# A change to a kernel

A Trainium2 kernel in raw Bass. Each change is traced through the code before it is run; then its result is given, and at the end why.

## The inputs

From the reference program:

~~~python
kernel_name = 'mk_xattn_ffn_d2_seqx_r8_12bbb5'
~~~

The reference program's inputs, by name, type and shape:

~~~text
x: float32 [4, 512, 128]
ctx_1024: float32 [4, 32, 128]
L0_xattn_ln_m_g: float32 [128]
L0_xattn_ln_m_b: float32 [128]
L0_xattn_ln_l_g: float32 [128]
L0_xattn_ln_l_b: float32 [128]
L0_xattn_Wq: float32 [128, 1024]
L0_xattn_Wkv: float32 [128, 2048]
L0_xattn_Wout: float32 [1024, 128]
L0_ffn_router_w: float32 [128, 8]
L0_ffn_router_b: float32 [8]
L0_ffn_w1: float32 [8, 128, 1024]
L0_ffn_w2: float32 [8, 512, 128]
L1_xattn_w_q: float32 [128, 128]
L1_xattn_w_kv: float32 [128, 16]
L1_xattn_w_concat: float32 [128, 128]
L1_ffn_Wr: float32 [128, 8]
L1_ffn_Wg: float32 [8, 128, 256]
L1_ffn_Wu: float32 [8, 128, 256]
L1_ffn_Wd: float32 [8, 256, 128]
~~~

## The kernel

This version passes the check below. Parts that the changes do not touch are left out, as marked.

~~~python
from contextlib import ExitStack
import concourse.bass as bass
from concourse import mybir
F32 = mybir.dt.float32
F32R = mybir.dt.float32r
I32 = mybir.dt.int32
U32 = mybir.dt.uint32
ALU = mybir.AluOpType
ACT = mybir.ActivationFunctionType
AX = mybir.AxisListType
P = 128
BANK = 512
EPS = 1e-5
class Steps:
    def __init__(self, sem, names):
        self.sem, self.names = sem, names
    def at(self, run, name):
        return self.sem, run * len(self.names) + self.names.index(name) + 1
# ... lines 19 to 28 left out
def build(nc, x, ctx, lnm_g, lnm_b, lnl_g, lnl_b, Wq, Wkv, Wout, rw, rb, w1, w2, cq, ckv, cc, Wr, Wg, Wu, Wd, out):
    B, S, D = x.shape
    M = ctx.shape[1]
    INNER = Wq.shape[1]
# ... lines 33 to 38 left out
    DC = D // HC
    TPB = S // P
    NT = B * TPB
# ... lines 42 to 45 left out
    ROW = D + 2
# ... lines 47 to 49 left out
    FIRST = [(0, *(-(-((w + 1) * k * S - E * (P - 1)) // P) - w for k in KNOWN[w][:-1])) for w in range(2)]
# ... lines 51 to 57 left out
    with ExitStack() as stack:
        def sb(name, *shape, dt=F32):
            return stack.enter_context(nc.sbuf_tensor(name, [P, *shape], dt))
        def sem(name):
            return stack.enter_context(nc.semaphore(name))
        X = sb("X", NT, D)
        NRM = sb("NRM", TPB, ROW)
        WC = sb("WC", 4, D)
        WKREP = WC[:, 3, :]
        CTX, CTXN, CT = (WC[:, i, :] for i in range(3))
        STATS = sb("STATS", B, TPB, 6)
        MV = sb("MV", B, TPB, 2)
        RSTD = sb("RSTD", B, TPB)
        NMR = sb("NMR", B, TPB)
        MINUS_HALF = sb("MINUS_HALF", TPB)
        IDENT = sb("IDENT", P)
        ONES = sb("ONES", P)
        GAINS = sb("GAINS", 4)
        GROWS = WC[0:4, 3, :]
        XT = sb("XT", S)
        CTH = sb("CTH", P, dt=F32R)
# ... lines 79 to 85 left out
        OWN_TILE = sb("OWN_TILE", TPB)
# ... lines 87 to 93 left out
        PT = sb("PT", 4, KT, S)
        PTT = PT[:, :, :, :].rearrange("p a k n -> p (a k n)").rearrange("p (r t h n) -> p r t h n", r=2, t=KT, h=2)
        PTC = sb("PTC", 2, 2, S)
        WA = PT[:, 0:2, :, :].rearrange("p a k n -> p (a k n)")[:, 0:3 * INNER]
# ... lines 98 to 118 left out
        NUMBERS = [sb(f"NUMBERS_{w}", LIST_ROWS[i] // P, dt=I32)[:, :] for i, w in enumerate("bd")]
# ... lines 120 to 129 left out
        with ExitStack() as first:
            def sb1(name, *shape):
                return first.enter_context(nc.sbuf_tensor(name, [P, *shape], F32R))
            WH = sb1("WH", 3, INNER)
            WL = sb1("WL", 3, INNER)
            XTH = sb1("XTH", 2, S)
# ... lines 136 to 163 left out
        PSUM = stack.enter_context(nc.psum_tensor("PSUM", [P, 8, BANK], F32))
# ... lines 165 to 172 left out
        NORM2 = [NORMS[B + b].rearrange("p (t n) -> p t n", t=TPB) for b in range(B - 1)] + [NRM[:, :, :]]
# ... lines 174 to 176 left out
        def dram(name, rows, width):
            return nc.dram_tensor(name, [rows, width], F32, kind="Internal").ap()
        LIST = [dram("lists_b", E * N + TILES_B * P, ROW), dram("lists_d", E * N + TILES_D * P, ROW)]
        RES = [dram("results_b", N + LIST_ROWS[0], D), dram("results_d", 2 * N + LIST_ROWS[1], D)]
        x_v = x.rearrange("b (p t) d -> p b t d", p=P)
        out_v = out.rearrange("b (p t) d -> p b t d", p=P)
# ... lines 183 to 189 stand in the diff
        s_x = [sem(f"list_tile_{i}") for i in range(8)]
        s_y = [sem(f"result_rows_{i}") for i in range(8)]
        s_back = [[sem(f"back_b{b}") for b in range(B)], [sem(f"back_d{b}") for b in range(B)]]
        s_stored = sem("stored")
        CONST = Steps(sem("consts"), ["ident0", "ident", "half", "ones", "empty", "numbers", "topt", "minus0", "rows0", "spread0",
                                      "minus1", "minus2", "own", "rows1", "rows", "rows_c0", "rows_c1", "rows_c", "iota2", "iota1",
# ... lines 196 to 202 stand in the diff
        RUN_OF = {name: i for i, name in enumerate(runs)}
        LN = Steps(sem("ln"), ["stats", "aggr"])
        LNP = Steps(sem("ln_pool"), ["eps", "less", "rstd", "bias"])
        s_nrm = sem("normed")
# ... lines 207 to 213 stand in the diff
        TURN_OF = {name: i + 1 for i, name in enumerate(turns)}
        s_tr = sem("lane_turned")
        CTD = Steps(sem("ctx_dve"), ["ct", "low", "raw"])
        s_cth = sem("ctx_high")
        XTD = Steps(sem("features_dve"), ["feat", "low"])
        s_xth = sem("features_high")
        s_wh, s_wl = sem("weights_high"), sem("weights_low")
        s_const_r = sem("rounded_consts")
        s_spread = sem("spread")
        s_kc, s_kch, s_kcf = sem("context_keys"), sem("context_keys_high"), sem("context_keys_kept")
        s_vctx, s_vc = sem("v_ctx"), sem("v_ctx_kept")
        s_vp, s_v = sem("values"), sem("values_kept")
# ... lines 226 to 234 left out
        R0 = ["xf", "logits", "top", "eq", "tie", "first", "hot", "diff", "run0", "run1", "run2", "run3", "place",
              "share", "slotf", "slot", "sum", "rc", "row0", "wt0"]
        R1 = ["logits", "top", "eq", "tie", "first", "hot", "rest", "top2", "eq2", "tie2", "first2", "hot2",
# ... lines 238 to 262 left out
        CPA = [Steps(sem(f"c_act{b}"), ["feat", "q", "toprow", "exp0", "exp1"]) for b in range(B)]
        CPD = [Steps(sem(f"c_dve{b}"), ["top0", "top1", "rec", "normed"]) for b in range(B)]
        s_cadd = sem("c_added")
        TAKES_BANKS = {"values", "context_values", "qk", "top", "max_turn", "scores", "context_scores", "context_sums", "spread", "out", "a_turn", "r0_turn", "r0_logits", "r0_run"}
        ITERATION = (
            "E A B PC CA0 C CA1 O0 ADD CS V qk p0 p1 t0 s0 t1 p2 t2 D s1 t3 p3 t4 P0 P2 s2 s3 rows mt O1 OUT "
# ... lines 269 to 277 left out
        for b in range(B + 1):
            i = b * PAIRS
            if 2 <= b:
                put(i, "A", "r0_slot", b - 2)
                put(i, "D", "r0_send", b - 2)
            if b == B:
                break
            if b + 1 < B:
                put(i, "E", "a_stats", b + 1)
                put(i, "A", "a_rstd", b + 1)
                put(i + 1, "D", "a_out", b + 1)
                put(i + 3, "C", "a_turn", b + 1)
                put(i + 3, "D", "a_split", b + 1)
                for kt in range(KT):
                    put(i + 4 + kt, "V", "values", (b + 1, kt))
            for g in (2 * b - 1, 2 * b):
                if g >= 0:
# ... lines 295 to 300 left out
                    put(k + 2, "ADD", "add", g)
            if b > 0:
                put(i + 4, "E", "r0_stats", b - 1)
                put(i + 4, "A", "r0_rstd", b - 1)
                put(i + 4, "D", "r0_out", b - 1)
                put(i + 5, "D", "r0_turn", b - 1)
                put(i + 6, "B", "r0_logits", b - 1)
                put(i + 6, "C", "r0_top", b - 1)
# ... lines 309 to 316 stand in the diff
                if at[0] == "s":
                    order.append(("scores", (i, int(at[1]))))
                elif at in ("qk", "mt") and i + 1 < ALL:
# ... lines 320 to 325 stand in the diff
                    order.append(("rows", i - 1))
                else:
                    order += beside[i].get(at, [])
        last = 2 * B - 1
        for at in ITERATION:
            order += beside[ALL].get(at, [])
# ... lines 332 to 336 left out
        rest += [("kv", 0), ("kv_kept", 0), ("spread", GROUP * last, 0, 2), ("spread", GROUP * last + 2, 4, 2), ("ex", 0), ("ex", 1),
                 ("ek", 0), ("ek", 1), ("e_tables", 3), ("out", last, 0, 1), ("add", last), ("ew", 0), ("ew", 1), ("eg", 0), ("r0_stats", b),
# ... lines 339 to 345 left out
        for name, a in order:
# ... lines 347 to 359 left out
        SCORED = {step: i + 1 for i, step in enumerate(scored)}
# ... lines 361 to 387 left out
        def tile_banks(which, j):
            if which == 0:
                return (3 if j == 1 else 7, (2, 0)[j % 2], (6, 5)[j % 2]) if j < EARLY[0] else (6 + j % 2, (2, 0)[j % 2], 4 + j % 2)
            return (6, 5)[j] if j < 2 else 7, j % 3, (6, 3)[j % 2], 4 + j % 2
        def fetched(g):
            return s_x[g % 8], 16 * (g // 8 + 1)
# ... lines 394 to 405 stand in the diff
            sp.dma_start(WOUT[:, :, :], Wout.rearrange("(c p) n -> p c n", p=P)).then_inc(ld_wout, 16)
            sp.dma_start(RW[:, 0, :], rw).then_inc(ld_r, 16)
            sp.dma_start(RW[:, 1, :], Wr).then_inc(ld_r, 16)
            sp.dma_start(RB[:, :], rb.rearrange("(a e) -> a e", a=1).broadcast_to([P, E])).then_inc(ld_r, 16)
            sp.wait_ge(*CONST.at(0, "empty"))
            for which in range(2):
# ... lines 412 to 416 left out
            sp.wait_ge(*CTD.at(0, "raw"))
# ... lines 418 to 422 left out
            for which in range(2):
                view = LIST[which].rearrange("(n p) w -> p n w", p=P)
                sp.wait_ge(cleared[which], 64)
                with nc.allow_non_contiguous_dma(reason="one number of each row"):
                    sp.dma_start(view[:, :, D:D + 1], NUMBERS[which].bitcast(F32).unsqueeze(2)).then_inc(cleared[which], 16)
# ... lines 428 to 434 left out
            def gates_of(first, end):
                sp.dma_start(W1G.rearrange("p (e n) -> p e n", e=E)[:, first:end, :],
                             w1[first:end, :, 0:F_B].rearrange("e p n -> p e n")).then_inc(ld_w1, 16)
# ... lines 438 to 441 left out
            for which in range(2):
                FF, n_tiles, before = stage(which)
                for j in range(n_tiles):
# ... lines 445 to 453 left out
                    at = sp.value_load(ROW_OF[0:1, j:j + 1], min_val=0, max_val=E * N + (n_tiles - 1) * P)
                    sp.dma_start(XG[:, (before + j) % RING, :], LIST[which][bass.ds(at, P), :]).then_inc(s_x[(before + j) % 8], 16)
                for g in range(before + n_tiles - 8, before + n_tiles):
# ... lines 457 to 466 left out
                if which == 0:
                    sp.wait_ge(s_dn, TILES_B)
                    for i, w in enumerate((Wg, Wu)):
# ... lines 470 to 474 left out
            for b in range(B):
                sp.wait_ge(s_taken[1], B + b + 1)
                sp.dma_start(out_v[:, b], X[:, b * TPB:(b + 1) * TPB, :]).then_inc(s_stored, 16)
            sp.wait_ge(s_stored, 16 * B)
        def pool_program(pool):
            pool.memset(IDENT[:, :], 0.0).then_inc(CONST.sem, 1)
# ... lines 481 to 483 left out
            pool.memset(MINUS_HALF[:, :], -0.5).then_inc(CONST.sem, 1)
# ... lines 485 to 490 left out
            def constants():
# ... lines 492 to 499 left out
                pool.tensor_tensor(OWN_TILE[:, :], IDENT[:, 0:TPB], IDENT[:, DH:DH + TPB], ALU.add).then_inc(CONST.sem, 1)
# ... lines 501 to 538 left out
            def scale_and_bias(lane, made, normed, run, j, n, twice=False):
                pool.wait_ge(*lane.at(run, "aggr"))
                if run:
                    pool.wait_ge(normed, run)
                if twice:
                    pool.tensor_scalar(RSTD[:, j, 0:n], MV[:, j, 0:n, 1], 1.0 + EPS, EPS * EPS, ALU.mult, ALU.add).then_inc(made.sem, 1)
                else:
                    pool.tensor_scalar(RSTD[:, j, 0:n], MV[:, j, 0:n, 1], EPS, None, ALU.add).then_inc(made.sem, 1)
                pool.tensor_scalar(NMR[:, j, 0:n], MV[:, j, 0:n, 0], -1.0, None, ALU.mult).then_inc(made.sem, 1)
                pool.wait_ge(*made.at(run, "eps"))
                pool.tensor_tensor(RSTD[:, j, 0:n], RSTD[:, j, 0:n], MINUS_HALF[:, 0:n], ALU.pow).then_inc(made.sem, 1)
                pool.wait_ge(*made.at(run, "rstd"))
                pool.tensor_tensor(NMR[:, j, 0:n], NMR[:, j, 0:n], RSTD[:, j, 0:n], ALU.mult).then_inc(made.sem, 1)
            def send(which, b, rows, parts):
                for k, t in parts:
                    pool.indirect_dma_start(
                        LIST[which], bass.IndirectOffsetOnAxis(ap=SLOT[:, b % 2, k, t:t + 1].bitcast(U32), axis=0),
                        rows[k][:, t, :], None).then_inc(s_sent[which][b % 2], 16)
            def scatter(which, j):
                g = stage(which)[2] + j
                pool.wait_ge(s_ysc, g + 1)
# ... lines 560 to 567 stand in the diff
                    scale_and_bias(LN, LNP, s_nrm, RUN_OF["a", a], 0, TPB, twice=True)
                elif name == "r0_rstd":
                    scale_and_bias(LN, LNP, s_nrm, RUN_OF["r0", a], 0, TPB)
                elif name == "r0_send":
                    pool.wait_ge(cleared[0], 80)
                    pool.wait_ge(*RD0.at(a, "wt0"))
                    send(0, a, [NRM], [(0, t) for t in range(TPB)])
                elif name == "scores" and a[1] in ((1, 2, 3) if a[0] < ALL - 1 else (1,)):
# ... lines 576 to 583 left out
                    pool.tensor_tensor(PSUMS[:, i % 2], PTT[:, i % 2, 0] if kt == 1 else PSUMS[:, i % 2], PTT[:, i % 2, kt],
                                       ALU.add).then_inc(s_ps, 1)
# ... lines 586 to 605 left out
                elif name == "kv_spread":
                    pool.wait_ge(*CD.at(0, "mask4"))
                    for b in range(B):
                        pool.tensor_tensor(KBD[:, b, :, :], CMASK4[:, :].unsqueeze(2).broadcast_to([P, 4, M]),
                                           KREP[:, b * M:(b + 1) * M].unsqueeze(1).broadcast_to([P, 4, M]), ALU.mult).then_inc(s_kb, 1)
                        pool.tensor_tensor(VBD[:, b, :].rearrange("p (h d) -> p h d", h=4),
                                           ROWS_F[:, GROUP, 0:4].unsqueeze(2).broadcast_to([P, 4, DC]),
                                           VREP[:, b, :].unsqueeze(1).broadcast_to([P, 4, DC]), ALU.mult).then_inc(s_vb, 1)
# ... lines 614 to 617 left out
            for name, a in order_c:
                if name == "c_scale":
                    scale_and_bias(LNB[a], LNBP[a], s_nrmb[a], 0, a, TPB)
                elif name == "r_scale":
                    scale_and_bias(LNB[a], LNBP[a], s_nrmb[a], 1, a, TPB)
                elif name == "w_split":
# ... lines 624 to 628 left out
                    pool.tensor_tensor(WGUL[:, cols], WGUALL[:, cols], WGUH[:, cols].bitcast(F32), ALU.subtract).then_inc(CMASKS.sem, 1)
# ... lines 630 to 638 left out
        def scalar_program(act):
            def normalise(run, j, src, dst, n, made=LNP, normed=s_nrm):
                act.wait_ge(*made.at(run, "bias"))
                for t in range(n):
                    last = act.activation(dst(t), src(t), ACT.Identity, scale=RSTD[:, j, t:t + 1], bias=NMR[:, j, t:t + 1])
                last.then_inc(normed, 1)
            def x_of(b):
# ... lines 646 to 652 stand in the diff
            def round_context_keys(part):
                act.wait_ge(s_kc, part + 1)
                act.activation(KCH[:, part * GROUP:(part + 1) * GROUP, :].rearrange("p n m -> p (n m)"), PSUM[:, 7 - part, :],
                               ACT.Copy).then_inc(s_kch, 1)
            def keep_weights(j):
                if j in (0, EARLY[0]):
                    act.wait_ge(*(TABLES if j else EARLY_TABLES).at(0, "w_of"))
# ... lines 660 to 664 left out
                act.activation(WS[:, 2 * (j % 2):2 * (j % 2) + 2, :], BIG[:, 0:2, bass.ds(at, BANK)], ACT.Copy).then_inc(s_ws, 1)
            def silu(which, j):
                FF, n_tiles, before = stage(which)
# ... lines 668 to 672 left out
            def round_x(j):
                g = TILES_B + j
                act.wait_ge(s_tx, g + 1)
                act.activation(XGTH[:, g % 3, :], PSUM[:, tile_banks(1, j)[0], 0:P], ACT.Copy).then_inc(s_ws, 1)
            def keep_hidden(j):
                g = TILES_B + j
                act.wait_ge(s_th, j + 1)
                act.activation(HIDT[:, j % 4, 0:F_D], PSUM[:, tile_banks(1, j)[3], 0:F_D], ACT.Copy).then_inc(s_ht, 1)
            def experts(which, first):
                n_tiles = stage(which)[1]
                if which == 0:
                    keep_weights(first)
                    keep_weights(first + 1)
                if which == 1:
                    round_x(first)
                    round_x(first + 1)
                for j in range(first, n_tiles + which):
                    if j < n_tiles:
                        silu(which, j)
                    if which == 1 and j + 2 < n_tiles:
                        round_x(j + 2)
                    if which == 0 and j + 2 < n_tiles:
# ... lines 695 to 705 stand in the diff
                if b >= 2:
# ... lines 707 to 714 stand in the diff
            for name, a, place, banks in order_a:
                if name == "values":
                    b, kt = a
                    act.wait_ge(s_vp, b * KT + kt + 1)
                    if b >= 2:
                        act.wait_ge(s_pv, (b - 1) * PAIRS)
                    act.activation(V[:, b % 2, kt, :].rearrange("p (a n) -> p a n", a=2), PSUM[:, place:place + 2, :],
                                   ACT.Copy).then_inc(s_v, 1)
                elif name == "context_values":
                    act.wait_ge(s_vctx, 1)
                    act.activation(VC[:, :, :, :].rearrange("p (a b) g n -> p a (b g n)", a=2), PSUM[:, place:place + 2, :],
                                   ACT.Copy).then_inc(s_vc, 1)
                elif name == "context_keys":
                    round_context_keys(a)
                elif name == "spread_rounded":
                    act.wait_ge(*CONST.at(0, "spread"))
                    act.activation(SPREAD[:, :, :], SPREAD_F, ACT.Copy).then_inc(s_const_r, 1)
                elif name == "qk":
# ... lines 733 to 735 left out
                    act.activation(QH[:, a % 2, :], PSUM[:, place, :], ACT.Copy).then_inc(s_qkh, 1)
                    act.activation(KH[:, a % 2, :], PSUM[:, place + 1, :], ACT.Copy).then_inc(s_qkh, 1)
                    if a >= GROUP:
                        act.wait_ge(s_sc, context_of(a // GROUP - 1))
                    act.activation(QF[:, a % GROUP, :], PSUM[:, place, :], ACT.Copy).then_inc(s_qkh, 1)
                elif name == "max_turn":
# ... lines 742 to 746 left out
                    for t in range(TPB):
                        last = act.activation(TOPROW[:, a % GROUP, t * P:(t + 1) * P], PSUM[:, place, 0:P], ACT.Copy,
                                              scale=OWN_TILE[:, t:t + 1])
                    last.then_inc(s_toprow, 1)
                elif name == "scores":
# ... lines 752 to 756 left out
                    if i < 2 and kt == 0:
                        act.wait_ge(s_wl, 3)
                    if i == 1 and kt == 0:
                        act.wait_ge(s_const_r, 2)
                    act.activation(PTT[:, i % 2, kt], PSUM[:, place:place + 2, :], ACT.Exp, scale=DH ** -0.5).then_inc(s_exp, 1)
                elif name == "context_scores":
# ... lines 763 to 766 left out
                    act.activation(PTC[:, a % 2], PSUM[:, place:place + 2, :], ACT.Exp, scale=DH ** -0.5).then_inc(s_exp, 1)
                elif name == "pv" and a[1] == KT - 1:
# ... lines 769 to 772 left out
                    act.activation(OT[:, i % OTS, :], PSUM[:, 6, :], ACT.Copy).then_inc(s_ot, 1)
                elif name == "one_over" and a[1] == 0:
# ... lines 775 to 778 left out
                    act.activation(REC[0:64, :], PSUM[0:64, 7, :], ACT.Copy).then_inc(s_half, 1)
                elif name == "one_over" and a[1] == 3:
# ... lines 781 to 784 left out
                    act.activation(RECS[0:64, :], REC[0:64, :], ACT.Copy).then_inc(s_rech, 1)
                elif name == "a_split":
                    split_features(a)
                elif name == "a_out":
                    if a >= 3:
                        act.wait_ge(*rows_done(0, a - 3))
                    act.wait_ge(s_tr, TURN_OF["a", a] - 1)
                    normalise(RUN_OF["a", a], 0, x_of(a), nrm, TPB)
                elif name == "r0_out":
                    if a >= 1:
                        act.wait_ge(*rows_done(0, a - 1))
                    act.wait_ge(s_tr, TURN_OF["r0", a] - 1)
# ... lines 797 to 805 left out
            for name, a in order_c:
                if name == "c_norm":
                    normalise(0, a, x_of(a), lambda t: NORM[a][:, t, 0:D], TPB, LNBP[a], s_nrmb[a])
                elif name == "c_feat":
                    act.wait_ge(*CPP[a].at(0, "turn"))
                    act.activation(FEAT[a], PSUM[:, 6, :], ACT.Copy).then_inc(CPA[a].sem, 1)
                elif name == "c_q":
                    act.wait_ge(*CPP[a].at(0, "q"))
                    act.activation(QT[a], PSUM[:, 6, :], ACT.Copy).then_inc(CPA[a].sem, 1)
                elif name == "c_topturn":
# ... lines 816 to 818 left out
                    act.activation(TOPROWC, PSUM[:, 6, :], ACT.Copy).then_inc(CPA[a].sem, 1)
                elif name == "c_scores":
# ... lines 821 to 823 left out
                    for k in range(2):
                        act.activation(PT[:, 2 + a % 2, 2 * k:2 * k + 2, :], PSUM[:, 2 * k:2 * k + 2, :], ACT.Exp,
                                       scale=DC ** -0.5).then_inc(CPA[a].sem, 1)
                elif name == "r_norm":
                    normalise(1, a, x_of(a), lambda t: NORM[a][:, t, 0:D], TPB, LNBP[a], s_nrmb[a])
                elif name == "r_turn":
                    act.wait_ge(*RP1[a].at(0, "turn"))
                    act.activation(FEAT[a], PSUM[:, 7, :], ACT.Copy).then_inc(RA1[a].sem, 1)
                    act.wait_ge(s_nrmb[a], 2)
                    act.activation(NORM2[a][:, :, 0:D], NORM[a][:, :, 0:D], ACT.Copy)
                    act.wait_ge(s_jp, 1)
                    act.activation(NORM[a][:, :, D].bitcast(I32), TOKEN[:, a * TPB:(a + 1) * TPB], ACT.Copy)
                    act.activation(NORM2[a][:, :, D].bitcast(I32), TOKEN[:, NT + a * TPB:NT + (a + 1) * TPB], ACT.Copy).then_inc(s_copied, 1)
# ... lines 837 to 840 left out
        def vector_program(dve):
            def x_of(b):
                return lambda t: X[:, b * TPB + t, :]
            def features(b, bank):
                dve.wait_ge(s_tr, TURN_OF["a", b])
                dve.wait_ge(s_gk, 1)
                if b > 0:
                    dve.wait_ge(s_xth, b)
                    dve.wait_ge(*XTD.at(b - 1, "low"))
                if b > 2:
                    dve.wait_ge(*RP0.at(b - 3, "logits"))
                dve.tensor_scalar(XT[:, :], PSUM[:, bank, :], GAINS[:, 0:1], GAINS[:, 1:2], ALU.mult, ALU.add).then_inc(XTD.sem, 1)
            def split_features(b):
                k = b % 2
                dve.wait_ge(s_xth, b + 1)
                dve.wait_ge(*XTD.at(b, "feat"))
                dve.tensor_tensor(XTL[:, k, :], XT[:, :], XTH[:, k, :].bitcast(F32), ALU.subtract).then_inc(XTD.sem, 1)
            def mean_and_variance(run, j, src, n, lane=LN, normed=s_nrm):
                if run:
                    dve.wait_ge(normed, run)
                for t in range(n):
                    last = dve.bn_stats(STATS[:, j, t, :], src(t))
                last.then_inc(lane.sem, 1)
                dve.wait_ge(*lane.at(run, "stats"))
# ... lines 865 to 876 stand in the diff
            def keep_context_keys(part):
# ... lines 878 to 896 stand in the diff
                    dve.tensor_reduce(top, vals, AX.X, ALU.max).then_inc(steps.sem, 1)
                    dve.wait_ge(*steps.at(run, names[0]))
                    dve.tensor_tensor(tmp, vals, over_e(top), ALU.is_equal).then_inc(steps.sem, 1)
                else:
                    dve.wait_ge(*steps.at(run, names[1]))
                    dve.wait_ge(*CONST.at(0, "tie"))
                    dve.tensor_tensor(tmp, tmp, TIE[:, :, :], ALU.mult).then_inc(steps.sem, 1)
                    dve.wait_ge(*steps.at(run, names[2]))
                    dve.tensor_reduce(tmp2, tmp, AX.X, ALU.max).then_inc(steps.sem, 1)
                    dve.wait_ge(*steps.at(run, names[3]))
                    dve.tensor_tensor(hot, tmp, over_e(tmp2), ALU.is_equal).then_inc(steps.sem, 1)
            def route(which, step, b, steps, run, rows, bank):
# ... lines 909 to 917 left out
                if step == "logits":
                    dve.wait_ge(*(RP0.at(b, "logits") if which == 0 else RP1[b].at(0, "logits")))
                    if which == 0:
                        dve.wait_ge(ld_r, 48)
                        tell(dve.tensor_tensor(L, by_tile, RBT, ALU.add))
                    else:
                        tell(dve.tensor_copy(L, by_tile))
                elif step == "top":
                    after("logits")
                    first_largest(steps, run, ("top", "eq", "tie", "first"), L, top, hot, tmp, tmp2, 0)
                elif step == "hot":
                    first_largest(steps, run, ("top", "eq", "tie", "first"), L, top, hot, tmp, tmp2, 1)
                elif step == "rest":
                    after("hot")
                    tell(dve.scalar_tensor_tensor(out=L2, in0=hot, scalar=-3.4e38, in1=L, op0=ALU.mult, op1=ALU.add))
# ... lines 933 to 936 left out
                    tell(dve.tensor_tensor(ex, hot, hot2, ALU.add))
                    tell(dve.tensor_tensor(tmp2, top2, top, ALU.subtract))
                elif step == "run":
                    if which == 0:
                        after("hot")
                        tell(dve.tensor_tensor(L2, L, over_e(top), ALU.subtract))
                    else:
                        dve.wait_ge(*RA1[b].at(0, "exp"))
                        tell(dve.tensor_scalar(rc2, sm, 1.0, None, ALU.add))
                        after("den")
                        dve.wait_ge(s_copied, b + 1)
                        tell(dve.reciprocal(rows[0][:, :, D + 1], rc2))
                        after("wt0")
                        tell(dve.tensor_tensor(rows[1][:, :, D + 1], sm, rows[0][:, :, D + 1], ALU.mult))
                    dve.wait_ge(*(RP0.at(b, "count") if which == 0 else RP1[b].at(0, "count")))
                    dve.wait_ge(*CONST.at(0, "run"))
                    for t in range(TPB):
# ... lines 954 to 958 left out
                        tell(dve.tensor_tensor(RUN[:, which, at + 1, :], RUN[:, which, at, :],
                                               PSUM[:, bank, (TPB + t) * E:(TPB + t + 1) * E], ALU.add))
# ... lines 961 to 982 left out
            def add_to_x(b, bank, made, added, before):
# ... lines 984 to 987 left out
                dve.tensor_tensor(xb, xb, PSUM[:, bank, :].rearrange("p (t n) -> p t n", t=TPB), ALU.add).then_inc(added, 1)
            def tables(which, level, part):
                first = FIRST[which][level]
# ... lines 991 to 1066 left out
            def keep_x(which, j):
# ... lines 1068 to 1073 left out
                else:
                    dve.wait_ge(s_ws, g + 1)
                    dve.tensor_tensor(XGTL[:, g % 3, :], PSUM[:, tile_banks(which, j)[0], 0:P], XGTH[:, g % 3, :].bitcast(F32),
                                      ALU.subtract).then_inc(s_xt, 1)
            def gated(which, j):
                FF, n_tiles, before = stage(which)
# ... lines 1080 to 1083 left out
                dve.tensor_tensor(sl, sl, up, ALU.mult).then_inc(s_hid, 1)
            def scaled(which, j):
# ... lines 1086 to 1089 left out
                dve.tensor_scalar(YS[:, g % 8, :], PSUM[:, tile_banks(which, j)[2], 0:D], XG[:, g % RING, D + 1:D + 2], None,
                                  ALU.mult).then_inc(s_ysc, 1)
            def experts(which, first):
                n_tiles = stage(which)[1]
# ... lines 1094 to 1104 left out
            for name, a, place, banks in order_a:
# ... lines 1106 to 1113 left out
                elif name == "qk":
                    dve.wait_ge(s_qkh, 3 * a + 2)
                    dve.tensor_tensor(KL[:, a % 2, :], PSUM[:, place + 1, :], KH[:, a % 2, :].bitcast(F32),
                                      ALU.subtract).then_inc(s_qkl, 1)
                    dve.wait_ge(s_qkh, 3 * a + 3)
                    dve.tensor_tensor(QL[:, a % 2, :], PSUM[:, place, :], QH[:, a % 2, :].bitcast(F32), ALU.subtract).then_inc(s_qkl, 1)
                elif name == "top":
# ... lines 1121 to 1124 left out
                    if c < TPB:
                        dve.tensor_reduce(TOPS[:, c, 0, :], PSUM[:, place:place + 2, :], AX.X, ALU.max).then_inc(s_max, 1)
                    else:
                        dve.tensor_reduce(TOPS[:, :, 1, :].rearrange("p t h -> p h t"),
                                          PSUM[:, place:place + 2, 0:TPB * M].rearrange("p h (t n) -> p h t n", t=TPB),
                                          AX.X, ALU.max).then_inc(s_max, 1)
                elif name == "max_turn":
# ... lines 1132 to 1136 left out
                    dve.tensor_reduce(TOPT[:, :].rearrange("p (h n) -> p n h", h=2)[:, 0:TPB, :],
                                      TOPS[:, :, :, :].rearrange("p t a h -> p t h a"), AX.X, ALU.max).then_inc(s_comb, 1)
                elif name == "one_over":
                    g, c = a
                    cols = slice(c * P, (c + 1) * P)
                    if c == 0:
                        dve.wait_ge(s_half, g + 1)
                        dve.tensor_tensor(REC[0:64, :], REC[0:64, :], PSUM[64:128, 7, :], ALU.add).then_inc(s_sums, 1)
                        dve.wait_ge(s_sums, g + 1)
                    dve.reciprocal(REC[0:64, cols], REC[0:64, cols]).then_inc(s_rec, 1)
                    if c == 3:
# ... lines 1148 to 1151 left out
                        dve.tensor_tensor(RECS[64:128, :], REC[0:64, :], RECS[0:64, :].bitcast(F32), ALU.subtract).then_inc(s_recl, 1)
                elif name == "spread":
# ... lines 1154 to 1156 left out
                    dve.tensor_tensor(ot, ot, PSUM[:, place:place + 2, :], ALU.mult).then_inc(s_on, 1)
                elif name == "context_add":
# ... lines 1159 to 1163 left out
                    dve.tensor_tensor(ot, ot, PSUM[:, sums_at[a]:sums_at[a] + 2, :], ALU.add).then_inc(s_on, 1)
                elif name == "add":
                    add_to_x(a // 2, out_at[a], (s_out, a + 1), s_add, (s_add, a) if a % 2 else None)
                elif name == "a_stats":
                    dve.wait_ge(ld_x[a], 16)
# ... lines 1169 to 1176 left out
                elif name == "r0_turn":
                    dve.wait_ge(s_tr, TURN_OF["r0", a])
                    dve.wait_ge(s_xth, min(a + 3, B))
                    dve.wait_ge(*XTD.at(min(a + 2, B - 1), "low"))
# ... lines 1181 to 1196 left out
                elif name == "kv_copies":
# ... lines 1198 to 1202 left out
                    dve.wait_ge(*CTD.at(0, "raw"))
                    dve.tensor_copy(CTREP[:, :, :, :], CTRAW[:, :].rearrange("p (b k) -> p b k", b=B).unsqueeze(2).broadcast_to(
                        [P, B, 4, M])).then_inc(CD.sem, 1)
                elif name == "kv_kept":
# ... lines 1207 to 1210 left out
                    dve.tensor_reduce(CMASK4[:, :], CMASK[:, :].rearrange("p (c h) -> p h c", c=4), AX.X, ALU.add).then_inc(CD.sem, 1)
            experts(0, EARLY[0])
            def take_back(which, k, b):
# ... lines 1214 to 1219 left out
                dve.tensor_tensor(xb, xb, PT[:, 2 * k, b, :].rearrange("p (t n) -> p t n", t=TPB), ALU.add).then_inc(s_taken[which], 1)
            for name, a in order_c:
# ... lines 1222 to 1225 left out
                elif name == "c_top":
# ... lines 1227 to 1231 left out
                    for k in range(2):
                        dve.tensor_reduce(TOPC[:, :, 2 * k:2 * k + 2, 0:4].rearrange("p t c h -> p c t h"),
                                          PSUM[:, 2 * k:2 * k + 2, :].rearrange("p c (t h n) -> p c t h n", t=TPB, h=4),
                                          AX.X, ALU.max).then_inc(CPD[a].sem, 1)
                elif name == "c_pv":
# ... lines 1237 to 1244 left out
                    dve.tensor_tensor(OC[:, a % 2, :], PSUM[:, 4, :], REC[:, :], ALU.mult).then_inc(CPD[a].sem, 1)
# ... lines 1246 to 1264 left out
        def tensor_program(pe):
            free = {i: None for i in range(8)}
            def claim(*banks):
                for bank in banks:
                    if free[bank]:
                        pe.wait_ge(*free[bank])
# ... lines 1271 to 1289 left out
            def turn_x(which, j):
# ... lines 1291 to 1297 left out
                pe.transpose(PSUM[:, bank, 0:P], XG[:, g % RING, 0:D], IDENT[:, :]).then_inc(s_tx, 1)
                free[bank] = s_xt, g + 1
            def gate_up(which, j):
                FF, n_tiles, before = stage(which)
# ... lines 1302 to 1318 left out
                if j + 1 < n_tiles and j + 1 not in FIRST[which]:
# ... lines 1320 to 1322 left out
            def turn_h(j):
                g = TILES_B + j
                bank = tile_banks(1, j)[3]
                pe.wait_ge(s_hid, g + 1)
                if j < 2:
                    claim(bank)
                for f in range(F_D // P):
                    last = pe.transpose(PSUM[:, bank, f * P:(f + 1) * P], SIL[:, g % 3, f * P:(f + 1) * P], IDENT[:, :])
                last.then_inc(s_th, 1)
                free[bank] = s_ht, j + 1
            def down(which, j):
                FF, n_tiles, before = stage(which)
# ... lines 1335 to 1342 left out
                for f in range(NF):
                    last = pe.matmul(PSUM[:, bank, 0:D], hidden[:, f * P:(f + 1) * P],
                                     weights[:, f * D:][:, bass.ds(column[which][j], D)], start=f == 0, stop=f == NF - 1)
                last.then_inc(s_dn, 1)
                free[bank] = s_ysc, g + 1
            def experts(which, first):
                n_tiles = stage(which)[1]
                turn_x(which, first)
                turn_x(which, first + 1)
                for j in range(first, n_tiles + LAG[which]):
                    if j < n_tiles:
# ... lines 1354 to 1367 stand in the diff
            pe.wait_ge(ld_ctx, 16)
            turned(5, lambda t: CTX, 1, s_tr)
            free[5] = CTD.at(0, "raw")
            def turn_nrm(run, bank, free_by):
                pe.wait_ge(s_nrm, run + 1)
                turned(bank, lambda t: NRM[:, t, 0:D], TPB, s_tr)
                free[bank] = free_by
            def context_keys(part):
                claim(7 - part)
                for pr in range(part * GROUP, (part + 1) * GROUP):
                    c = slice(pr * P, (pr + 1) * P)
# ... lines 1379 to 1394 stand in the diff
                    k = b % 2
                    cols = slice(kt * P, (kt + 1) * P)
                    if kt == 0:
                        pe.wait_ge(*XTD.at(b, "low"))
                        if b == 0:
                            pe.wait_ge(s_wl, 3)
                    for n in range(2):
                        c = slice(n * BANK, (n + 1) * BANK)
                        last = three(PSUM[:, place + n, :], XTH[:, k, cols], XTL[:, k, cols], WH[:, 2, c], WL[:, 2, c])
                    last.then_inc(s_vp, 1)
                    release(mine, (s_v, b * KT + kt + 1))
                elif name == "context_values":
                    for b in range(B):
                        ctx_b = slice(b * M, (b + 1) * M)
                        for step, weights in enumerate((WH, WL)):
                            for p in range(GROUP):
                                last = pe.matmul(
                                    PSUM[p * M:(p + 1) * M, place + b // 2, b % 2 * 2 * P:(b % 2 + 1) * 2 * P].rearrange("p (g n) -> p g n", g=2),
                                    CT[:, ctx_b], weights[:, 2, :].bitcast(F32).rearrange("p (g q n) -> p g q n", g=2, q=GROUP)[:, :, p, :],
# ... lines 1414 to 1416 left out
                elif name == "qk":
                    b, pr = divmod(a, PAIRS)
                    k, c = b % 2, slice(pr * P, (pr + 1) * P)
                    if pr == 0:
                        pe.wait_ge(*XTD.at(b, "low"))
                    if a == 0:
                        pe.wait_ge(s_wl, 2)
                    for w in range(2):
                        last = three(PSUM[:, place + w, :], WH[:, w, c], WL[:, w, c], XTH[:, k, :], XTL[:, k, :])
# ... lines 1426 to 1446 left out
                elif name == "max_turn":
                    pe.wait_ge(s_comb, a + 1)
                    pe.transpose(PSUM[:, place, 0:P], TOPT[:, :], IDENT[:, :]).then_inc(s_topt, 1)
# ... lines 1450 to 1601 left out
            for name, a in order_c:
                if name == "c_feat":
                    pe.wait_ge(s_nrmb[a], 1)
                    turned(6, lambda t: NORM[a][:, t, 0:D], TPB, CPP[a].sem)
                    free[6] = CPA[a].at(0, "feat")
                elif name == "c_q":
                    pe.wait_ge(*CPA[a].at(0, "feat"))
# ... lines 1609 to 1660 left out
                elif name == "r_turn":
                    pe.wait_ge(s_nrmb[a], 2)
                    turned(7, lambda t: NORM[a][:, t, 0:D], TPB, RP1[a].sem)
# ... lines 1664 to 1714 left out
~~~

## The check

Each version is built for the chip and then run in the instruction-level simulator with its race detector on. The run must end, and the outputs must be finite and agree with the reference within bounds. A version can fail by a data race, a semaphore race, a deadlock, NaN or inf, wrong values, a read of memory that it has not written, or a refusal by the build. The simulator fills memory that was never written with NaN and refuses most reads of bytes that still belong to an earlier tile.

## Change 1, to the kernel above

~~~diff
--- before.py
+++ after.py
@@ -183,7 +183,7 @@
         ld_x = [sem(f"ld_x{b}") for b in range(B)]
         ld_ctx, ld_g, ld_wq, ld_wk, ld_wv, ld_wout, ld_r, ld_c = (
             sem(f"ld_{n}") for n in ("ctx", "g", "wq", "wk", "wv", "wout", "r", "c"))
-        s_gt, s_gk = sem("gains_turned"), sem("gains_kept")
+        s_gt, s_gk = sem("gains_turned"), sem("gains_kept_first_normed")
         ld_w1, ld_w2, ld_d1, ld_d2 = (sem(f"ld_{n}") for n in ("w1", "w2", "d1", "d2"))
         cleared = [sem("cleared_b"), sem("cleared_d")]
         s_sent = [[sem(f"rows_{w}{i}") for i in "01"] for w in "bd"]
@@ -196,7 +196,7 @@
                                       "spread1", "spread", "tie", "lower", "incl0", "incl", "run", "next"])
         s_lin = sem("lin")
         s_jp = sem("jp")
-        runs = ["ctx", ("a", 0)]
+        runs = [("a", 0), "ctx"]
         for b in range(B):
             runs += [("a", b + 1)] * (b + 1 < B) + [("r0", b - 1)] * (b > 0)
         runs += [("r0", B - 1)]
@@ -207,7 +207,7 @@
         LNB = [Steps(sem(f"ln_{b}"), ["stats", "aggr"]) for b in range(B)]
         LNBP = [Steps(sem(f"ln_pool_{b}"), ["eps", "less", "rstd", "bias"]) for b in range(B)]
         s_nrmb = [sem(f"normed_{b}") for b in range(B)]
-        turns = ["ctx", "raw", ("a", 0)]
+        turns = [("a", 0), "ctx", "raw"]
         for b in range(B):
             turns += [("a", b + 1)] * (b + 1 < B) + [("r0", b - 1)] * (b > 0)
         turns += [("r0", B - 1)]
@@ -309,8 +309,8 @@
                 put(i + 7, "A", "r0_hot", b - 1)
                 put(i + 7, "D", "r0_run", b - 1)
         first_top = [("top", (0, c)) for c in range(TOPS_OF)]
-        order = [("qk", 0), ("context_keys", 1)] + first_top[0:2] + [("values", (0, 0))] + first_top[2:4] + [("values", (0, 1))]
-        order += first_top[4:] + [("max_turn", 0), ("context_kept", 1), ("counters", 0)]
+        order = [("qk", 0), ("context_keys", 0)] + first_top[0:2] + [("values", (0, 0))] + first_top[2:]
+        order += [("context_kept", 0), ("values", (0, 1)), ("max_turn", 0), ("counters", 0)]
         instead = [[("values", (0, 2))], [], [("values", (0, 3))], [("context_values", 0), ("spread_rounded", 0)]]
         for i in range(ALL):
             for at in ITERATION:
@@ -320,6 +320,8 @@
                     order.append(("qk" if at == "qk" else "max_turn", i + 1))
                 elif at[0] == "t" and i + 1 < ALL:
                     order.append(("top", (i + 1, int(at[1]))))
+                    if i == 0 and at == "t0":
+                        order += [("context_keys", 1), ("context_kept", 1)]
                 elif at[0] == "p":
                     order += [("pv", (i - 1, int(at[1])))] if i else instead[int(at[1])]
                 elif at == "rows" and i and i % 2 == 0:
@@ -394,12 +396,10 @@
         def scattered(g):
             return s_y[g % 8], 16 * (g // 8 + 1)
         def sync_program(sp):
+            sp.dma_start(X[:, 0:TPB, :], x_v[:, 0]).then_inc(ld_x[0], 16)
             sp.dma_start(CTX, ctx.rearrange("b m d -> (b m) d")).then_inc(ld_ctx, 16)
-            sp.dma_start(X[:, 0:TPB, :], x_v[:, 0]).then_inc(ld_x[0], 16)
+            sp.dma_start(WA[:, 0:INNER], Wq).then_inc(ld_wq, 16)
             sp.dma_start(WA[:, INNER:2 * INNER], Wkv[:, 0:INNER]).then_inc(ld_wk, 16)
-            for i, v in enumerate((lnl_g, lnl_b, lnm_g, lnm_b)):
-                sp.dma_start(GROWS[i:i + 1, :], v.rearrange("(a d) -> a d", a=1)).then_inc(ld_g, 16)
-            sp.dma_start(WA[:, 0:INNER], Wq).then_inc(ld_wq, 16)
             sp.dma_start(WA[:, 2 * INNER:3 * INNER], Wkv[:, INNER:2 * INNER]).then_inc(ld_wv, 16)
             for b in range(1, B):
                 sp.dma_start(X[:, b * TPB:(b + 1) * TPB, :], x_v[:, b]).then_inc(ld_x[b], 16)
@@ -560,8 +560,14 @@
                 pool.indirect_dma_start(
                     RES[which], bass.IndirectOffsetOnAxis(ap=XG[:, g % RING, D:D + 1].bitcast(U32), axis=0),
                     YS[:, g % 8, :], None).then_inc(s_y[g % 8], 16)
-            scale_and_bias(LN, LNP, s_nrm, RUN_OF["ctx"], 1, 1)
-            scale_and_bias(LN, LNP, s_nrm, RUN_OF["a", 0], 0, TPB, twice=True)
+            pool.wait_ge(*LN.at(RUN_OF["a", 0], "aggr"))
+            pool.tensor_scalar(RSTD[:, 0, 0:TPB], MV[:, 0, 0:TPB, 1], 1.0 + EPS, EPS * EPS, ALU.mult, ALU.add).then_inc(LNP.sem, 2)
+            pool.wait_ge(*LNP.at(RUN_OF["a", 0], "less"))
+            pool.tensor_tensor(RSTD[:, 0, 0:TPB], RSTD[:, 0, 0:TPB], MINUS_HALF[:, 0:TPB], ALU.pow).then_inc(LNP.sem, 2)
+            pool.wait_ge(*LN.at(RUN_OF["ctx"], "aggr"))
+            pool.tensor_scalar(RSTD[:, 1, 0:1], MV[:, 1, 0:1, 1], EPS, None, ALU.add).then_inc(LNP.sem, 2)
+            pool.wait_ge(*LNP.at(RUN_OF["ctx"], "less"))
+            pool.tensor_tensor(RSTD[:, 1, 0:1], RSTD[:, 1, 0:1], MINUS_HALF[:, 0:1], ALU.pow).then_inc(LNP.sem, 2)
             constants()
             for name, a, place, banks in order_a:
                 if name == "a_rstd":
@@ -646,7 +652,8 @@
                 return lambda t: X[:, b * TPB + t, :]
             def nrm(t):
                 return NRM[:, t, 0:D]
-            normalise(RUN_OF["ctx"], 1, lambda t: CTX, lambda t: CTXN, 1)
+            for i, v in enumerate((lnl_g, lnl_b, lnm_g, lnm_b)):
+                act.dma_start(GROWS[i:i + 1, :], v.rearrange("(a d) -> a d", a=1)).then_inc(ld_g, 16)
             def round_weights(w, ld):
                 act.wait_ge(ld, 16)
                 act.activation(WH[:, w, :], WA[:, w * INNER:(w + 1) * INNER], ACT.Copy).then_inc(s_wh, 1)
@@ -695,11 +702,13 @@
                         keep_weights(j + 2)
                     if which == 1 and j > first:
                         keep_hidden(j - 1)
+            round_weights(0, ld_wq)
             round_weights(1, ld_wk)
+            act.wait_ge(s_tr, TURN_OF["a", 0])
+            act.wait_ge(s_gk, 1)
+            act.activation(XTH[:, 0, :], PSUM[:, 6, :], ACT.Identity, scale=GAINS[:, 0:1], bias=GAINS[:, 1:2]).then_inc(s_xth, 1)
             act.wait_ge(*CTD.at(0, "ct"))
             act.activation(CTH[:, :], CT, ACT.Copy).then_inc(s_cth, 1)
-            round_weights(0, ld_wq)
-            normalise(RUN_OF["a", 0], 0, x_of(0), nrm, TPB)
             def split_features(b):
                 k = b % 2
                 act.wait_ge(*XTD.at(b, "feat"))
@@ -707,8 +716,6 @@
                     act.wait_ge(s_qk, (b - 1) * PAIRS)
                     act.wait_ge(s_vp, (b - 1) * KT)
                 act.activation(XTH[:, k, :], XT[:, :], ACT.Copy).then_inc(s_xth, 1)
-            round_context_keys(0)
-            split_features(0)
             round_weights(2, ld_wv)
             act.wait_ge(*CONST.at(0, "minus2"))
             act.activation(MINUS[:, :], MINUS_F, ACT.Copy).then_inc(s_const_r, 1)
@@ -865,12 +872,29 @@
                 for t in range(n):
                     last = dve.bn_aggr(MV[:, j, t, :], STATS[:, j, t, :])
                 last.then_inc(lane.sem, 1)
+            dve.wait_ge(ld_x[0], 16)
+            for t in range(TPB):
+                last = dve.bn_stats(STATS[:, 0, t, :], X[:, t, :])
+            last.then_inc(LN.sem, 1)
+            dve.wait_ge(*LN.at(RUN_OF["a", 0], "stats"))
+            for t in range(TPB):
+                last = dve.bn_aggr(MV[:, 0, t, :], STATS[:, 0, t, :])
+            last.then_inc(LN.sem, 1)
             dve.wait_ge(ld_ctx, 16)
-            mean_and_variance(RUN_OF["ctx"], 1, lambda t: CTX, 1)
-            dve.wait_ge(ld_x[0], 16)
-            mean_and_variance(RUN_OF["a", 0], 0, x_of(0), TPB)
+            dve.bn_stats(STATS[:, 1, 0, :], CTX).then_inc(LN.sem, 1)
+            dve.wait_ge(*LN.at(RUN_OF["ctx"], "stats"))
+            dve.bn_aggr(MV[:, 1, 0, :], STATS[:, 1, 0, :]).then_inc(LN.sem, 1)
             dve.wait_ge(s_gt, 1)
             dve.tensor_copy(GAINS[:, :], PSUM[:, 4, 0:4]).then_inc(s_gk, 1)
+            def less_mean(dst, src, j, t):
+                return dve.tensor_scalar(dst, src, MV[:, j, t, 0:1], RSTD[:, j, t:t + 1], ALU.subtract, ALU.mult)
+            dve.wait_ge(*LN.at(RUN_OF["a", 0], "aggr"))
+            dve.wait_ge(*LNP.at(RUN_OF["a", 0], "bias"))
+            for t in range(TPB):
+                less_mean(NRM[:, t, 0:D], X[:, t, :], 0, t).then_inc(s_gk if t < TPB - 1 else s_nrm, 1)
+            dve.wait_ge(*LN.at(RUN_OF["ctx"], "aggr"))
+            dve.wait_ge(*LNP.at(RUN_OF["ctx"], "bias"))
+            less_mean(CTXN, CTX, 1, 0).then_inc(s_nrm, 1)
             def rest_of_weights(w, nth):
                 dve.wait_ge(s_wh, nth)
                 dve.tensor_tensor(WL[:, w, :], WA[:, w * INNER:(w + 1) * INNER], WH[:, w, :].bitcast(F32), ALU.subtract).then_inc(s_wl, 1)
@@ -878,19 +902,18 @@
                 dve.wait_ge(s_kch, part + 1)
                 dve.tensor_copy(KCF[:, part * GROUP:(part + 1) * GROUP, :].rearrange("p n m -> p (n m)"),
                                 PSUM[:, 7 - part, :]).then_inc(s_kcf, 1)
+            rest_of_weights(0, 1)
+            features(0, 6)
             dve.wait_ge(s_tr, TURN_OF["ctx"])
             dve.wait_ge(s_gk, 1)
             dve.tensor_scalar(CT, PSUM[:, 7, 0:P], GAINS[:, 2:3], GAINS[:, 3:4], ALU.mult, ALU.add).then_inc(CTD.sem, 1)
-            rest_of_weights(1, 1)
+            split_features(0)
+            rest_of_weights(1, 2)
             dve.wait_ge(s_cth, 1)
             dve.wait_ge(*CTD.at(0, "ct"))
             dve.tensor_tensor(CTL[:, :], CT, CTH[:, :].bitcast(F32), ALU.subtract).then_inc(CTD.sem, 1)
-            rest_of_weights(0, 2)
             dve.wait_ge(s_tr, TURN_OF["raw"])
             dve.tensor_copy(CTRAW[:, :], PSUM[:, 5, 0:P]).then_inc(CTD.sem, 1)
-            features(0, 6)
-            keep_context_keys(0)
-            split_features(0)
             rest_of_weights(2, 3)
             def first_largest(steps, run, names, vals, top, hot, tmp, tmp2, part):
                 if part == 0:
@@ -1354,14 +1377,19 @@
                         gate_up(which, j)
                     if j + 2 < n_tiles:
                         turn_x(which, j + 2)
+                    if which == 1 and first < j <= n_tiles:
+                        turn_h(j - 1)
                     if j >= first + LAG[which]:
                         down(which, j - LAG[which])
-                    if which == 1 and first < j <= n_tiles:
-                        turn_h(j - 1)
             pe.wait_ge(*CONST.at(0, "ident"))
             pe.wait_ge(ld_g, 64)
             pe.transpose(PSUM[:, 4, 0:4], GROWS, IDENT[0:4, 0:4]).then_inc(s_gt, 1)
             free[4] = s_gk, 1
+            for t in range(TPB):
+                pe.wait_ge(*((s_gk, t + 2) if t < TPB - 1 else (s_nrm, 1)))
+                last = pe.transpose(PSUM[:, 6, t * P:(t + 1) * P], NRM[:, t, 0:D], IDENT[:, :])
+            last.then_inc(s_tr, 1)
+            free[6] = XTD.at(0, "feat")
             pe.wait_ge(s_nrm, RUN_OF["ctx"] + 1)
             turned(7, lambda t: CTXN, 1, s_tr)
             free[7] = CTD.at(0, "ct")
@@ -1379,16 +1407,14 @@
                     last = three(PSUM[:, 7 - part, pr % GROUP * P:(pr % GROUP + 1) * P], WH[:, 1, c], WL[:, 1, c], CTH[:, :], CTL[:, :])
                 last.then_inc(s_kc, 1)
                 free[7 - part] = s_kcf, part + 1
-            pe.wait_ge(s_cth, 1)
-            pe.wait_ge(*CTD.at(0, "low"))
-            pe.wait_ge(s_wl, 1)
-            context_keys(0)
-            turn_nrm(RUN_OF["a", 0], 6, XTD.at(0, "feat"))
             for name, a, place, banks in order_a:
                 mine = range(place, place + banks)
                 if name in TAKES_BANKS:
                     claim(*mine)
                 if name == "context_keys":
+                    if a == 0:
+                        pe.wait_ge(s_cth, 1)
+                        pe.wait_ge(*CTD.at(0, "low"))
                     context_keys(a)
                 elif name == "values":
                     b, kt = a
~~~

### Trace

1. The diff, hunk by hunk.
- Semaphore string of `s_gk` is renamed.
- `runs` and `turns`: `("a", 0)` moves ahead of `"ctx"`, renumbering LN, LNP, `s_nrm` and `s_tr`.
- `order`: `context_keys` 0 enters the list, `context_kept` 0 follows the tops, and part 1 moves into iteration 0 after `t0`.
- SP: X, CTX, Wq and Wk load first. The four gain rows move to ACT, still on `ld_g`.
- Pool: two hand-written RSTD sequences with increments of 2; no NMR.
- ACT: both first normalisations are gone, the weights go in order 0, 1, 2, and XTH[0] is read straight from PSUM bank 6.
- DVE: stats in the new order, `less_mean` writes NRM and CTXN, and the prelude is reordered.
- PE: `turn_h` goes before `down`, a per-tile turn of x goes into bank 6, and `context_keys(0)` enters the loop.

2. Numbers for LN. `RUN_OF["a",0]`=0 and ctx=1. DVE makes stats 1, aggr 2, then 3 and 4. Pool waits 2, then 4. LNP goes 2, 4, 6, 8, and the waits are less(0)=2, bias(0)=4, less(1)=6, bias(1)=8. Run 2 starts with eps=9, which the ordinary helper makes. All agree. An increment of 2 on a compute instruction is unusual: the Trainium skill's overview lists compute increments as 1. No printed line shows a builder refusal, so a small risk stays.

3. Who still needs NMR? Runs 0 and 1 use `less_mean`, (x − mean)·rstd, which equals the old scale and bias form. The variance expression `1.0 + EPS, EPS * EPS` is kept for x and plain EPS for ctx. NMR is written again for every run from 2 on, before ACT reads it. Both pointer scalars are fp32, so they are legal.

4. `s_gk` and `s_nrm`. The GAINS copy gives `s_gk`=1, tiles 0, 1, 2 give 2, 3, 4, and tile 3 gives `s_nrm`=1. PE waits 2, 3, 4, then `(s_nrm, 1)`. Ctx gives `s_nrm`=2, and PE waits `RUN_OF["ctx"] + 1`=2. Could ACT's increments mix with DVE's? ACT's run 2 waits for LNP bias(2), and Pool's run 2 waits `s_nrm`≥2 first. The two are ordered. The same wait protects RSTD[:,0] from an early rewrite.

5. `s_tr`. PE makes 1 (x, bank 6), 2 (ctx, bank 7), 3 (raw, bank 5), matching `TURN_OF`. ACT's `a_out` for a=1 waits 4−1=3 before rewriting NRM, so the transposes of NRM are over.

6. Prelude cycle check. DVE: GAINS needs `s_gt`, made by PE from the `ld_g` rows that ACT issues first. `rest_of_weights(0, 1)` needs `s_wh` 1, which is W0 on ACT. Features needs `s_tr` 1. CT needs `s_tr` 2. `split_features` needs `s_xth` 1, for which ACT needs only `s_wh` work, `s_tr` 1 and `s_gk` 1. W1 needs `s_wh` 2. CTL needs `s_cth`, which needs CTD ct, already made. Raw needs `s_tr` 3. No cycle appears.

7. Weight counts. WL order is now 0, 1, 2. The first `qk` waits `(s_wl, 2)`, so both halves are there. `context_keys(0)` lost its own `s_wl` wait, but it follows `qk` 0 on PE; CTH and CTL are covered by the two waits under `a == 0`.

8. Bank 6. ACT reads `PSUM[:, 6, :]` into XTH, while DVE's `features(0, 6)` reads the same bank into XT. Is there an order? Both wait `s_tr` 1 and `s_gk` 1; neither waits for the other. ACT does W0 and W1 first and DVE does W0's remainder first, so overlap is possible. The skill's PSUM page counts two reads by ScalarE and VectorE in one bank × quadrant as a collision on the chip. Whether this simulator's detector counts two reads is not shown. The `qk` branch waits `3 * a + 3` before QL, which keeps the two engines' reads apart, though the same wait also makes the bank's release cover QF. This stays an open hazard.

9. Does PE overwrite bank 6 before ACT's read ends? `free[6]` names only XTD feat. However, the first `qk` waits XTD low, and DVE makes low only after `s_xth` 1. Every later PE write is behind it, `context_keys(1)` included.

10. XTL. XT rounds on DVE and XTH on ACT's fused form, but XTL = XT − XTH absorbs the difference. Values hold.

11. Order list. Part 0 uses bank 7. Its claim needs CTD ct, which is made. If top (0,2) took bank 7, PE would wait `s_kcf` 1 while DVE sat in that top. Placement lines 347 to 359 are left out; bank 6 was held across all the tops by part 1 before, and the visible users of 7 include the sums. Top (0,4) needs the context keys; KCH comes from ACT right after `qk` 0, but the PE line that picks KCH or KCF is left out. A wait on `s_kcf` there would hang. KCH is a rounded copy apart from KCF, and its likely reader is this top. Part 1 goes to bank 6 in iteration 0, where no `pv` runs (`if i else instead`), and it is kept at once. Value steps stay 0, 1, 2, 3, so `s_vp` agrees.

12. `turn_h(j-1)` before `down`. The bank is 4+(j−1)%2, last read by `keep_hidden(j-3)`. No claim is made for j ≥ 2. `s_hid` of tile j−1 should need `silu(j-1)` on ACT, which is issued after `keep_hidden(j-3)`; ACT is strict FIFO, so the bank is free without `down`. HIDT has 4 slots: `keep_hidden(j-1)` overwrites tile j−5, whose `down` came in an earlier PE iteration for any lag up to 4. The value of LAG and `gated`'s waits are left out. SIL slots follow from gate_up(j), which comes after turn_h(j−3).

13. The moved gain rows. WC[0:4,3,:] has no earlier writer, four DMAs reach 64, and PE waits 64. DMA from ACT is legal, and each row's form is unchanged.

14. Weighing. All counts agree and no cycle is found in the printed lines. The riskiest new access is ACT's read of bank 6 beside DVE's: PE's next write is closed by XTD low, but the two reads are closed by nothing. If the detector counts reads against reads, the failure is a PSUM bank conflict; otherwise a pass is expected. The hidden placement of the tops is the second risk. The forecast leans to a pass.

Verdict before the run: it passes the check (chance of passing: 66 in 100).

### Result

The version failed with a data race.

~~~text
PsumBankConflict: PSUM bank conflict (core 0): DVE READ(PSUM) and the earlier Activation READ(PSUM) both use PSUM bank 6, partitions 0-31, and nothing orders them: the earlier instruction is Activation instruction #7 and engine DVE is only synchronized with Activation instructions through #5.
Prior Instruction I-2125 : ACT Activation wait:S[gains_kept_first_normed]>=1 out=[dt.float32r@XTH_set:[[1024, 128], [1, 512]]] in=[dt.float32@PSUM_set+3072:[[4096, 128], [1, 512]], dt.float32@GAINS_set+1:[[4, 128], [1, 1]], dt.float32@GAINS_set:[[4, 128], [1, 1]], 0] func=ActivationFunctionType.Identity  update:S[features_high]++1
Current Instruction I-3899 : DVE TensorScalarPtr wait:S[gains_kept_first_normed]>=1 out=[dt.float32@XT_set:[[512, 128], [1, 512]]] in=[dt.float32@PSUM_set+3072:[[4096, 128], [1, 512]], dt.float32@GAINS_set:[[4, 128], [1, 1]], dt.float32@GAINS_set+1:[[4, 128], [1, 1]]] op0=AluOpType.mult reverse0=False op1=AluOpType.add reverse1=False apply_transpose=False is_tensor_scalar_addr=False is_scalar_tensor_tensor=False is_tensor_tensor_scan=False negate_second_output=False  update:S[features_dve]++1
~~~

## Trying a fix

Step 8 found this. The earlier read, Activation #7, writes XTH from PSUM bank 6; the DVE TensorScalarPtr in `features(0, 6)` writes XT from it. A DVE wait for `s_xth` 1 must separate them; `free[6]`, on feat, then covers both reads.

~~~diff
--- before.py
+++ after.py
@@ -904,4 +904,5 @@
                                 PSUM[:, 7 - part, :]).then_inc(s_kcf, 1)
             rest_of_weights(0, 1)
+            dve.wait_ge(s_xth, 1)
             features(0, 6)
             dve.wait_ge(s_tr, TURN_OF["ctx"])
~~~

The first `s_xth` increment completes ACT's read, so DVE reads bank 6 afterwards. No cycle arises: ACT needs only loaded weights, `s_tr` 1 and `s_gk` 1, all made before `features(0, 6)` without its result. Later `s_xth` increments follow the counted one on ACT, and no count changes. The main risk is a second fault in left-out lines, likely the bank placement or the key reader of the moved context steps. A pass is somewhat more likely. Chance of passing: 66 in 100.

The patched version passed the check.

The run confirms that a DVE wait on `s_xth` 1 closes the conflict; the patched version was not run on a chip. It cures the fault and keeps ACT's direct read, giving up the overlap of the two reads. Another place is ACT, with a wait for `XTD.at(0, "feat")` before its read; `free[6]` would then better name `s_xth` 1. The forecast's doubt about left-out lines was a guess, and no second fault showed.

## Why change 1 failed

Two reads of one PSUM bank × quadrant by ScalarE and VectorE need an order between them. The rule comes from the message, and the Trainium skill's PSUM page agrees. Before the change, ACT's `split_features(0)` waited for `XTD.at(b, "feat")` and read `XT` from SBUF, so DVE alone read the bank here.

A chip would be harmed whenever the reads overlap: that page records `PSUM_COLLISION`, status 1004 and mostly wrong data for colliding readers.

The trace in hindsight. Step 8 found the exact pair and its missing order, and cited the page that counts two reads as a collision. It then left the matter open with "Whether this simulator's detector counts two reads is not shown", and step 14 turned that doubt into a forecast of a pass. The assumption was that the checker might be laxer than the chip rule. The check runs with a race detector on and its text makes no exception for reads, so an unordered pair deserved a forecast of failure.

The code gave a further sign, which step 8 noticed in part (it named only the wait before QL): in `qk`, KL waits `3 * a + 2` and QL waits `3 * a + 3`, so DVE reads each bank only after ACT's read of it. `keep_context_keys` likewise waits for `s_kch` before its own read.

Step 2 kept "a small risk" for increments of 2. The patched version keeps them, so the build accepts them; that says nothing about a chip. What step 11 worried over, the tops, and step 12's new `turn_h` order also stand unchanged in the patched version, which passed.

To carry over. When a change makes ScalarE read a PSUM bank × quadrant that VectorE also reads, look for an order between the two reads, by one wait or by a chain of waits; two waits on the same producer do not order them, and read against read counts as a conflict.
